# A change to a kernel

A Trainium2 kernel in raw Bass. Each change is traced through the code before it is run; then its result is given, and at the end why.

## The inputs

From the reference program:

~~~python
kernel_name = 'mk_conv_seq_d2_conv_nhwc128_r4_c4fa64'
~~~

The reference program's inputs, by name, type and shape:

~~~text
x: float32 [1, 64, 64, 32]
L0_conv_tm_ln_in_w: float32 [2, 32]
L0_conv_tm_ln_in_b: float32 [2, 32]
L0_conv_tm_ap_w: float32 [2, 32, 32]
L0_conv_tm_ap_b: float32 [2, 32]
L0_conv_tm_ag_w: float32 [2, 32, 32]
L0_conv_tm_ag_b: float32 [2, 32]
L0_conv_tm_bp_w: float32 [2, 32, 32]
L0_conv_tm_bp_b: float32 [2, 32]
L0_conv_tm_bg_w: float32 [2, 32, 32]
L0_conv_tm_bg_b: float32 [2, 32]
L0_conv_tm_g_w: float32 [2, 32, 32]
L0_conv_tm_g_b: float32 [2, 32]
L0_conv_tm_lnout_w: float32 [2, 32]
L0_conv_tm_lnout_b: float32 [2, 32]
L0_conv_tm_zo_w: float32 [2, 32, 32]
L0_conv_tm_zo_b: float32 [2, 32]
L0_conv_ta_ln_w: float32 [2, 32]
L0_conv_ta_ln_b: float32 [2, 32]
L0_conv_ta_q_w: float32 [2, 32, 128]
L0_conv_ta_k_w: float32 [2, 32, 128]
L0_conv_ta_v_w: float32 [2, 32, 128]
L0_conv_ta_b_w: float32 [2, 32, 4]
L0_conv_ta_g_w: float32 [2, 32, 128]
L0_conv_ta_g_b: float32 [2, 128]
L0_conv_ta_o_w: float32 [2, 128, 32]
L0_conv_ta_o_b: float32 [2, 32]
L0_conv_pt_ln_w: float32 [32]
L0_conv_pt_ln_b: float32 [32]
L0_conv_pt_1_w: float32 [32, 128]
L0_conv_pt_1_b: float32 [128]
L0_conv_pt_2_w: float32 [128, 32]
L0_conv_pt_2_b: float32 [32]
L1_conv_w1: float32 [32, 8]
L1_conv_b1: float32 [8]
L1_conv_gamma: float32 [8]
L1_conv_beta: float32 [8]
L1_conv_mean: float32 [8]
L1_conv_var: float32 [8]
L1_conv_w2: float32 [8, 200]
L1_conv_b2: float32 [200]
~~~

## The kernel

This version passes the check below. Parts that the changes do not touch are left out, as marked.

~~~python
from contextlib import ExitStack
import concourse.bass as bass
from concourse import mybir
ALU = mybir.AluOpType
ACT = mybir.ActivationFunctionType
F32 = mybir.dt.float32
F32R = mybir.dt.float32r
AX_X = mybir.AxisListType.X
N = 64
C = 32
GB = 128 // C
RB = N // GB
F = RB * N
HALF = F // 2
HB = RB // 2
H = 4
CH = C // 2
TAPS = 25
KS = 5
PAD = KS // 2
G8 = 8
PW = N + 2 * PAD
PH = RB + 2 * PAD
VEC = {}
# ... lines 25 to 30 left out
           "tm0_gb", "tm1_gb", "ta0_gb", "ta1_gb",
           "eps5", "eps5x16", "eps3", "mask_g0", "mask_g1", "lo_z", "lo_w", "lo_q", "lo_pair", "lo_row"):
    VEC[_n] = len(VEC)
VEC["b2"] = len(VEC)
NVEC = VEC["b2"] + TAPS
TAW = 2 * 128 + GB * H + C
CONST = ("center", "mean", "ident", "bdscale", "pair")
def build_program(nc, z_rows, z_cols, vecs, consts, selrow, tm_w, tm_rows, ta_w, ta_qk, pt_w, inv_w1, inv_w2, out):
    with ExitStack() as ctx:
        def sb(name, cols, dt=F32, parts=128):
            return ctx.enter_context(nc.sbuf_tensor(name, [parts, cols], dt))
        signals = {}
        NORMS = ("tm0_ln", "tm0_lng", "tm0_lno", "tm1_ln", "tm1_lno", "ta0_ln", "ta1_ln", "pt_ln")
        RAISES = {"abproj": 8, "abtanh": 8, "ab": 8, "t": 4, "tB_act": 1, "tB_dve": 1, "bhi": 1, "braw": 32, "bias_hop": 16,
                  "yproj": 8, "y_act": 4, "y_dve": 4, "fill": 16, "fill_act": 16, "opened": 8, "xhi": 1, "xlo": 1, "xstacked": 16 * GB * 4}
        RAISES.update({k: 16 for k in ("scores", "max", "shifted", "exp", "sum", "rinv", "probs", "ptrans", "PT", "av", "avout", "og")})
        def shared(name):
            for norm in NORMS:
                if name == norm + "_xn":
                    return "ln_xn", 2 * [n for n in NORMS if n not in LN_BIAS_FOLDED].index(norm)
                if name.startswith(norm + "_"):
                    return "ln_" + name[len(norm) + 1:], 2 * NORMS.index(norm)
            for kind in ("tm", "ta"):
                if name[:2] == kind and name[2] in "01" and name[3] == "_":
                    return kind + name[3:], int(name[2]) * RAISES.get(name[4:], 2)
            return name, 0
        def sig(name):
            name = shared(name)[0]
            if name not in signals:
                signals[name] = ctx.enter_context(nc.semaphore(name))
            return signals[name]
        def at(name, count):
            return shared(name)[1] + count
        psum = ctx.enter_context(nc.psum_tensor("psum", [128, 8 * HALF], F32))
        bank = [psum[:, i * HALF:(i + 1) * HALF] for i in range(8)]
# ... lines 66 to 74 left out
        def V(name):
            return vec[:, VEC[name]:VEC[name] + 1]
        def K(name):
            i = CONST.index(name)
            return cst[:, 128 * i:128 * i + 128]
# ... lines 80 to 90 left out
        Y = sb("Y", H * F)
        xbd = sb("xbd", RB * 128)
        vals = sb("vals", 8 * HALF)
        gth = sb("gth", GB * F)
        og = sb("og", GB * F)
# ... lines 96 to 100 left out
        rinv = sb("rinv", 16 * 8)
        NE = 4
        soft = sb("soft", 8 * HALF)
        E_ = [soft[:, i * HALF:(i + 1) * HALF] for i in range(NE)]
        PN = [soft[:, i * HALF:(i + 1) * HALF] for i in (4, 5)]
        PT = [soft[:, i * HALF:(i + 1) * HALF] for i in (6, 7)]
# ... lines 107 to 111 left out
        gateR = sb("gateR", F)
# ... lines 113 to 121 left out
        brow = y[0:16, :]
        avout = [y[:, i * 256:(i + 1) * 256] for i in range(2)]
        z1T = sb("z1T", F)
        z1R = sb("z1R", F)
        z2R = sb("z2R", F)
        z2T, z4T, z3T = z0R, z0T, z1R
        perm = [vals[:, 0:F], vals[:, F:2 * F], gate]
        arrive = [vals[:, 2 * F:3 * F], vals[:, 3 * F:4 * F], z1T]
        qk = soft[0:32, 0:2 * 2 * H * 128]
        rowraw = gate[0:2, :]
        rowhi = th[0:2, :].bitcast(F32R)
        ivw2raw = gth[:, 0:TAPS * 128]
        w2hi = Y[:, 0:TAPS * 128].bitcast(F32R)
        hid = [og[:, i * HALF:(i + 1) * HALF] for i in range(8)]
        xpad = soft[:, 0:PH * PW]
        zr = og[:, 2 * F:3 * F]
        zhi = og[:, 3 * F:4 * F].bitcast(F32R)
        zst = sb("zst", F, F32R)
        NPROD, NSUM = 8, 4
        prod = [gth[:, i * F:(i + 1) * F] for i in range(4)] + [vals[:, i * F:(i + 1) * F] for i in range(4)]
        psums = [lnroom[:, i * F:(i + 1) * F] for i in range(NSUM)]
        res = Y[:, 0:F]
        hop = [nc.dram_tensor(f"hop{i}", (128, F), F32, kind="Internal").ap() for i in range(3)]
        bias_hop = [nc.dram_tensor(f"bias_hop{i}", (GB * H, F), F32, kind="Internal").ap() for i in range(2)]
        def half(buf, ch):
            return buf[:, ch * HALF:(ch + 1) * HALF]
        def raw_cols(ap):
            return ap.rearrange("p (n r g) -> p n g r", n=HB, g=GB)
        def sorted_cols(ap):
            return ap.rearrange("p (n g r) -> p n g r", n=HB, g=GB)
        xpad_v = xpad[:, :].rearrange("p (a b) -> p a b", b=PW)
        def window(ch, dr, dn):
            r0 = PAD + HB * ch + dr
            return xpad_v[:, r0:r0 + HB, PAD + dn:PAD + dn + N]
        def rows8(ap):
            return ap.rearrange("p (a b) -> p a b", b=N)
        TILES = 16
        LAG_P, LAG_A = 3, 4
        def tile_of(t):
            return t // 8, 2 * (t % 8)
        YBANKS = ((2, 3, 6, 7), (0, 1, 4, 5))
        FILL_STEPS = ((), (), (), ("v0", "g0"), ("v1", "g2"), ("v2",), ("v3", "g1"), ("v4", "g3"), ("v5",),
                      ("v6", "g4"), ("v7", "g6"), ("g5",), ("g7",))
        OUT_PARTS = {True: ((0, 2, 0, RB, 8), (2, GB, 0, HB, 12), (2, GB, HB, RB, TILES)),
                     False: ((0, 2, 0, HB, 4), (0, 2, HB, RB, 8), (2, GB, 0, HB, 12), (2, GB, HB, RB, TILES))}
        OUT_STEPS = {True: (16, 18, None), False: (16, 17, 18, None)}
        FILL = [k for step in FILL_STEPS for k in step]
        def filled(kind):
            return FILL.index(kind) + 1
        def opened(kind):
            return [k for k in FILL if k[0] == "g"].index(kind) + 1
        TAP_ORDER = sorted(range(TAPS), key=lambda p: (p % KS != PAD, p))
        HEAD_SINGLES, PAIRS = 1, 12
        SUMS = [(i,) for i in range(HEAD_SINGLES)]
        SUMS += [(HEAD_SINGLES + 2 * i, HEAD_SINGLES + 2 * i + 1) for i in range(PAIRS)]
        SUMS += [(i,) for i in range(HEAD_SINGLES + 2 * PAIRS, TAPS)]
        def term_of(tap):
            return [tap in taps for taps in SUMS].index(True)
        def kern_banks(i):
            return psum[:, (2 + 2 * (i % 3)) * HALF:(4 + 2 * (i % 3)) * HALF]
        WARM_START, WARM_LN, WARM_HOP, WARM_HEAD = 3, 5, 4, 2
        WARM_TAIL, WARM_END = (0, 0, 0, 0), 2
        WARM_STEP = [1 if t in (3, 4, 5) else 0 for t in range(TILES + LAG_P)]
        WARM_TRIANGLE, WARM_KERNEL = 2, 6
        LN = {
            "tm0_ln": (z0R, x, 0, (0, 1), (2, 3), "tm0_lnin", "eps5"),
            "tm0_lng": (z0T, xg, 1, (0, 1), (2, 3), "tm0_lnin", "eps5"),
            "tm0_lno": (tB, y, 0, (6, 7), (4, 5), "tm0_lnout", "eps5x16"),
            "tm1_ln": (upd, x, 0, (0, 1), (2, 3), "tm1_lnin", "eps5"),
            "tm1_lno": (tB, y, 0, (0, 1), (4, 5), "tm1_lnout", "eps5x16"),
            "ta0_ln": (upd, x, 0, (0, 1), (2, 3), "ta0_ln", "eps5"),
            "ta1_ln": (z3T, x, 0, (0, 1), (2, 3), "ta1_ln", "eps5"),
            "pt_ln": (z4T, x, 0, (0, 1), (2, 3), "pt", "eps5"),
        }
        LN_OF_SUM = ("tm1_ln", "ta0_ln")
        LN_BIAS_FOLDED = ("tm0_lno", "tm1_lno", "pt_ln")
        block = ctx.enter_context(nc.Block())
        @block.sync
        def _(sp):
# ... lines 201 to 207 left out
            def relayout(i, name):
                sp.wait_ge(sig(f"{name}_permuted"), at(f"{name}_permuted", 1))
                sp.dma_start(hop[i][:, :], perm[i][:, :]).then_inc(sig(f"{name}_hop"), 16)
                sp.wait_ge(sig(f"{name}_hop"), at(f"{name}_hop", 16))
                for g in range(GB):
                    sp.dma_start(arrive[i][g * C:(g + 1) * C, :].rearrange("c (s f) -> c s f", s=GB),
                                 hop[i][:, g * RB * RB:(g + 1) * RB * RB].rearrange("(s c) f -> c s f", s=GB),
                                 ).then_inc(sig(f"{name}_arrived"), 16)
# ... lines 216 to 218 left out
            def stack(st, parts, blocks=range(GB)):
                for part in parts:
                    src, ready = (xhi, "xhi") if part < 2 else (xlo, "xlo")
                    sp.wait_ge(sig(f"{st}_{ready}"), at(f"{st}_{ready}", 1))
                    for g in blocks:
                        sp.dma_start(xstack[part * C:(part + 1) * C, g * F:(g + 1) * F].bitcast(F32),
                                     src[g * C:(g + 1) * C, :].bitcast(F32)).then_inc(sig(f"{st}_xstacked"), 16)
            def attention(st, s):
                stack(st, (0,), (0, 1))
                sp.wait_ge(sig(f"{st}_brow"), at(f"{st}_brow", 2))
                sp.dma_start(bias_hop[s][:, :], brow).then_inc(sig(f"{st}_bias_hop"), 16)
                stack(st, (0,), (2, 3))
                sp.wait_ge(sig(f"{st}_bias_hop"), at(f"{st}_bias_hop", 16))
                for part in range(2):
                    sp.dma_start(braw[part * N:(part + 1) * N, :].rearrange("q (h k) -> q h k", h=H),
                                 bias_hop[s].rearrange("(h g) (r k) -> (g r) h k", h=H, k=N)).then_inc(sig(f"{st}_braw"), 16)
                stack(st, (1, 2, 3))
# ... lines 236 to 245 left out
        def _(pool):
# ... lines 247 to 253 left out
            def permute(i, name, src, ready):
                pool.wait_ge(sig(ready), at(ready, 2))
                pool.tensor_copy(perm[i][:, :].rearrange("p (g n r) -> p r g n", g=GB, n=RB),
                                 src[:, :].rearrange("p (r g n) -> p r g n", g=GB, n=RB)).then_inc(sig(f"{name}_permuted"), 1)
            def settle(i, name, dst, is_gate=False):
                pool.wait_ge(sig(f"{name}_arrived"), at(f"{name}_arrived", 16 * GB))
                src = arrive[i][:, :].rearrange("p (s r n) -> p r s n", s=GB, n=RB)
                dst = dst[:, :].rearrange("p (r s n) -> p r s n", s=GB, n=RB)
                if is_gate:
                    op = pool.tensor_scalar(dst, src, 0.5, 0.5, ALU.mult, ALU.add)
                else:
                    op = pool.tensor_copy(dst, src)
                op.then_inc(sig(f"{name}_settled"), 1)
            permute(0, "z1", z1T, "tm0_z")
            permute(1, "gate1", th, "tm1_gtanh")
            settle(0, "z1", z1R)
            settle(1, "gate1", gateR, is_gate=True)
            def attention(st):
                for t in range(TILES + LAG_A):
                    if t < TILES:
                        pool.wait_ge(sig(f"{st}_rinv"), at(f"{st}_rinv", t + 1))
                        if t >= 2:
                            pool.wait_ge(sig(f"{st}_ptrans"), at(f"{st}_ptrans", t - 1))
                        pool.tensor_tensor(
                            PN[t % 2][:, :].rearrange("p (a k) -> p a k", k=N),
                            E_[t % NE][:, :].rearrange("p (a k) -> p a k", k=N),
                            rinv[:, 8 * t:8 * t + 8].unsqueeze(2).broadcast_to([128, 8, N]), ALU.mult,
                        ).then_inc(sig(f"{st}_probs"), 1)
                    if t >= LAG_A:
                        u = t - LAG_A
                        gp, r = tile_of(u)
                        pos = slice(r * N, (r + 2) * N)
                        pair = slice(2 * gp, 2 * gp + 2)
                        pool.wait_ge(sig(f"{st}_opened"), at(f"{st}_opened", opened(f"g{2 * (2 * gp + 1) + r // HB}")))
                        pool.wait_ge(sig(f"{st}_avout"), at(f"{st}_avout", u + 1))
                        pool.tensor_tensor(
                            og[:, :].rearrange("p (g f) -> p g f", g=GB)[:, pair, pos],
                            gth[:, :].rearrange("p (g f) -> p g f", g=GB)[:, pair, pos],
                            avout[u % 2][:, :].rearrange("p (g f) -> p g f", g=2), ALU.mult).then_inc(sig(f"{st}_og"), 1)
            permute(2, "z2", z2R, "tm1_z")
            settle(2, "z2", z2T)
            attention("ta0")
            attention("ta1")
            pool.wait_ge(sig("ta1_probs"), at("ta1_probs", TILES))
            pool.memset(xpad[:, :], 0.0).then_inc(sig("xpad_zero"), 1)
            for i in range(PAIRS):
# ... lines 300 to 305 left out
        def _(act):
            def squares(name):
                src, dst, sset, cb, vb, w, eps = LN[name]
                for ch in range(2):
                    act.wait_ge(sig(f"{name}_centered"), at(f"{name}_centered", ch + 1))
                    nc.scalar.activation(half(sq[sset], ch), bank[cb[ch]][:, :], ACT.Square).then_inc(sig(f"{name}_sq"), 1)
            def log_variance(name, ch):
                src, dst, sset, cb, vb, w, eps = LN[name]
                act.wait_ge(sig(f"{name}_var"), at(f"{name}_var", ch + 1))
                nc.scalar.activation(half(logv[sset], ch), bank[vb[ch]][:, :], ACT.Ln, bias=V(eps)).then_inc(sig(f"{name}_logv"), 1)
            def inverse_deviation(name, ch):
                sset = LN[name][2]
                act.wait_ge(sig(f"{name}_logv"), at(f"{name}_logv", ch + 1))
                nc.scalar.activation(half(rstd[sset], ch), half(logv[sset], ch), ACT.Exp, scale=-0.5).then_inc(sig(f"{name}_rstd"), 1)
            def deviations(name):
                for ch in range(2):
                    log_variance(name, ch)
                    inverse_deviation(name, ch)
            def layer_norm(name, then_tanh=True):
                nc.scalar.preload_act_table_set("natural_log_exp_and_others")
                squares(name)
                deviations(name)
                if then_tanh:
                    nc.scalar.preload_act_table_set("exp_and_others")
# ... lines 330 to 337 left out
            def ab_tanh(st, tiles):
                for u in tiles:
                    act.wait_ge(sig(f"{st}_abproj"), at(f"{st}_abproj", u + 1))
                    if u >= 2:
                        act.wait_ge(sig(f"{st}_ab"), at(f"{st}_ab", u - 1))
                    nc.scalar.activation(
                        abth[:, (u % 2) * 256:(u % 2) * 256 + 256].rearrange("p (g k) -> p g k", g=GB),
                        bank[4 + u % 4].rearrange("p (g k) -> p g k", g=GB)[:, :, 2 * C:4 * C],
                        ACT.Tanh, scale=0.5).then_inc(sig(f"{st}_abtanh"), 1)
            def gate_tanh(st, s):
                for ch in range(2):
                    act.wait_ge(sig(f"{st}_gproj"), at(f"{st}_gproj", ch + 1))
                    act.wait_ge(sig("halfgb"), at("halfgb", 1))
                    nc.scalar.activation(half(th, ch), bank[(2, 0)[s] + ch], ACT.Tanh, bias=halfgb[:, s:s + 1],
                                         scale=0.5).then_inc(sig(f"{st}_gtanh"), 1)
            def t_out(st):
                for b in (0, 2):
                    act.wait_ge(sig(f"{st}_t"), at(f"{st}_t", b + 1))
                    nc.scalar.activation(tP[:, :].rearrange("m (n g c) -> m c g n", g=GB, c=C)[:, 8 * b:8 * b + 8],
                                         bank[4 + b][0:64, :].rearrange("m (c g n) -> m c g n", c=8, g=GB),
                                         ACT.Copy).then_inc(sig(f"{st}_tP_act"), 1)
            def t_back(st):
                act.wait_ge(sig(f"{st}_ttr"), at(f"{st}_ttr", 1))
                nc.scalar.activation(sorted_cols(half(tB, 0)), raw_cols(bank[2][:, :]), ACT.Copy).then_inc(sig(f"{st}_tB_act"), 1)
# ... lines 362 to 379 left out
            def attention(st, s):
                layer_norm(f"{st}_ln")
                for ch in range(2):
                    act.wait_ge(sig(f"{st}_bproj"), at(f"{st}_bproj", ch + 1))
                    nc.scalar.activation(brow[:, ch * HALF:(ch + 1) * HALF], bank[4 + ch][0:16, :],
                                         ACT.Copy).then_inc(sig(f"{st}_brow"), 1)
                for ch in range(2):
                    for h in (0, 2):
                        act.wait_ge(sig(f"{st}_yproj"), at(f"{st}_yproj", 4 * ch + h + 1))
                        nc.scalar.activation(half(Y[:, h * F:(h + 1) * F], ch), bank[YBANKS[ch][h]],
                                             ACT.Copy).then_inc(sig(f"{st}_y_act"), 1)
                def fill(kind):
                    n = int(kind[1])
                    act.wait_ge(sig(f"{st}_fill"), at(f"{st}_fill", filled(kind)))
                    src = bank[6 + FILL.index(kind) % 2]
                    if kind[0] == "g":
                        op = nc.scalar.activation(gth[:, n * HALF:(n + 1) * HALF], src, ACT.Tanh,
                                                  bias=halfgb[:, 2 + s:3 + s], scale=0.5)
                    else:
                        op = nc.scalar.activation(vals[:, n * HALF:(n + 1) * HALF], src, ACT.Copy)
                    op.then_inc(sig(f"{st}_fill_act"), 1)
                def values_out(u):
                    act.wait_ge(sig(f"{st}_av"), at(f"{st}_av", u + 1))
                    if u >= 2:
                        act.wait_ge(sig(f"{st}_og"), at(f"{st}_og", u - 1))
                    nc.scalar.activation(
                        avout[u % 2][:, :].rearrange("p (g a q) -> p a g q", g=2, a=2),
                        psum[:, 4 * HALF:6 * HALF].rearrange("p (a f) -> p a f", a=2)[:, :, 0:128].rearrange("p a (g q) -> p a g q", g=2),
                        ACT.Copy).then_inc(sig(f"{st}_avout"), 1)
                def transposed_out(u):
                    act.wait_ge(sig(f"{st}_ptrans"), at(f"{st}_ptrans", u + 1))
                    if u >= 2:
                        act.wait_ge(sig(f"{st}_av"), at(f"{st}_av", u - 1))
                    nc.scalar.activation(PT[u % 2], bank[2 + u % 2], ACT.Copy).then_inc(sig(f"{st}_PT"), 1)
                for t in range(TILES + LAG_A):
                    if t < len(FILL_STEPS):
                        for kind in FILL_STEPS[t]:
                            fill(kind)
                    if LAG_P <= t < TILES + LAG_P:
                        transposed_out(t - LAG_P)
                    if t < TILES:
                        act.wait_ge(sig(f"{st}_shifted"), at(f"{st}_shifted", t + 1))
                        nc.scalar.activation(E_[t % NE], E_[t % NE], ACT.Exp).then_inc(sig(f"{st}_exp"), 1)
                    if t >= LAG_A:
                        values_out(t - LAG_A)
            attention("ta0", 0)
            attention("ta1", 1)
            layer_norm("pt_ln", False)
            act.wait_ge(sig("folded"), 1)
            for n in range(0, 8, 2):
                act.wait_ge(sig("pt_hproj"), at("pt_hproj", n + 1))
                nc.scalar.activation(hid[n], bank[4 + n % 4], ACT.Relu, bias=folded[:, 2:3]).then_inc(sig("pt_hact"), 1)
            act.wait_ge(sig("bn_ready"), at("bn_ready", 1))
            for ch in range(2):
                act.wait_ge(sig("inv_zproj"), at("inv_zproj", ch + 1))
                nc.scalar.activation(half(zr, ch), bank[2 + ch][:, :], ACT.Relu, bias=bnscale[:, 3:4],
                                     scale=bnscale[:, 2:3]).then_inc(sig("inv_zr"), 1)
            for ch in range(2):
                act.wait_ge(sig("inv_acc"), len(SUMS))
                nc.scalar.activation(half(res, ch), bank[ch][:, :], ACT.Copy).then_inc(sig("inv_result"), 1)
        @block.vector
        def _(dve):
            def layer_norm(name):
                src, dst, sset, cb, vb, w, eps = LN[name]
                if name in LN_BIAS_FOLDED:
                    for ch in range(2):
                        dve.wait_ge(sig(f"{name}_rstd"), at(f"{name}_rstd", ch + 1))
                        nc.vector.scalar_tensor_tensor(half(dst, ch), bank[cb[ch]], V(w + "_w"), half(rstd[sset], ch),
                                                       ALU.mult, ALU.mult).then_inc(sig(f"{name}_x"), 1)
                    return
                for ch in range(2):
                    dve.wait_ge(sig(f"{name}_rstd"), at(f"{name}_rstd", ch + 1))
                    nc.vector.tensor_tensor(half(xn[sset], ch), bank[cb[ch]][:, :], half(rstd[sset], ch),
                                            ALU.mult).then_inc(sig(f"{name}_xn"), 1)
                    dve.wait_ge(sig(f"{name}_xn"), at(f"{name}_xn", ch + 1))
                    nc.vector.tensor_scalar(half(dst, ch), half(xn[sset], ch), V(w + "_w"), V(w + "_b"),
                                            ALU.mult, ALU.add).then_inc(sig(f"{name}_x"), 1)
            nc.vector.memset(sq[0][:, 0:256], 0.0).then_inc(sig("blank"), 1)
            dve.wait_ge(sig("in_vec"), at("in_vec", 16))
            nc.vector.tensor_scalar(halfgb[:, :], vec[:, VEC["tm0_gb"]:VEC["tm0_gb"] + 4], 0.5, None, ALU.mult).then_inc(sig("halfgb"), 1)
            dve.wait_ge(sig("in_rows"), at("in_rows", 32))
            nc.vector.tensor_copy(selr[:, :], selraw[:, :]).then_inc(sig("rows_ready"), 1)
            nc.vector.tensor_copy(rowhi[:, :], rowraw[:, :]).then_inc(sig("rows_hi"), 1)
            dve.wait_ge(sig("rows_hi"), at("rows_hi", 1))
            nc.vector.scalar_tensor_tensor(rows[:, :], rowhi.bitcast(F32), V("lo_row")[0:2, :], rowraw[:, :],
                                           ALU.mult, ALU.add).then_inc(sig("rows_ready"), 1)
            layer_norm("tm0_ln")
            dve.wait_ge(sig("in_const"), at("in_const", 16))
            nc.vector.tensor_copy(pairr[:, :], K("pair")).then_inc(sig("pair_ready"), 1)
            for s in range(2):
                dve.wait_ge(sig("qk_product"), at("qk_product", s + 1))
                nc.vector.tensor_tensor(wyh[:, s * 512:(s + 1) * 512].rearrange("p (h m) -> p h m", h=H),
                                        bank[6 + s][:, :].rearrange("p (h m) -> p h m", h=H),
                                        K("bdscale").unsqueeze(1).broadcast_to([128, H, 128]), ALU.mult).then_inc(sig("wyh_ready"), 1)
            def involution_weights():
                dve.wait_ge(sig("in_ivw2"), at("in_ivw2", 16))
                nc.vector.tensor_copy(w2hi, ivw2raw).then_inc(sig("w2_hi"), 1)
            def other_weights():
                dve.wait_ge(sig("w2_hi"), at("w2_hi", 1))
                nc.vector.scalar_tensor_tensor(w2s[:, :], w2hi.bitcast(F32), V("lo_w"), ivw2raw,
                                               ALU.mult, ALU.add).then_inc(sig("w2_ready"), 1)
            def attention_weights():
                dve.wait_ge(sig("in_taw"), at("in_taw", 16))
                for s in range(2):
                    nc.vector.tensor_scalar(wohalf[:, s * C:(s + 1) * C], taw[:, s * TAW + 272:s * TAW + 304], 0.5, None,
                                            ALU.mult).then_inc(sig("wo_ready"), 1)
                nc.vector.tensor_copy(wvghi.rearrange("p (s m) -> p s m", s=2),
                                      taw[:, :].rearrange("p (s m) -> p s m", s=2)[:, :, 0:256]).then_inc(sig("wvg_hi"), 1)
                dve.wait_ge(sig("wvg_hi"), at("wvg_hi", 1))
                nc.vector.scalar_tensor_tensor(wvg[:, :].rearrange("p (s m) -> p s m", s=2),
                                               wvghi.bitcast(F32).rearrange("p (s m) -> p s m", s=2), V("lo_q"),
                                               taw[:, :].rearrange("p (s m) -> p s m", s=2)[:, :, 0:256],
                                               ALU.mult, ALU.add).then_inc(sig("wvg_ready"), 1)
                dve.wait_ge(sig("bn_a"), at("bn_a", 1))
                nc.vector.tensor_tensor(bnscale[:, 2:3], bnscale[:, 1:2], V("bn_gamma"), ALU.mult).then_inc(sig("bn_b"), 1)
                nc.vector.tensor_tensor(bnscale[:, 0:1], V("bn_b1"), V("bn_mean"), ALU.subtract).then_inc(sig("bn_b"), 1)
                dve.wait_ge(sig("bn_b"), at("bn_b", 2))
                nc.vector.scalar_tensor_tensor(bnscale[:, 3:4], bnscale[:, 0:1], bnscale[:, 2:3], V("bn_beta"),
                                               ALU.mult, ALU.add).then_inc(sig("bn_ready"), 1)
            def ab_product(st):
                for u in range(8):
                    dve.wait_ge(sig(f"{st}_abtanh"), at(f"{st}_abtanh", u + 1))
                    for i2 in range(2):
                        for ch in range(2):
                            src = slice(64 * i2, 64 * i2 + 64)
                            last = nc.vector.scalar_tensor_tensor(
                                ab[64 * ch:64 * ch + 64, (2 * u + i2) * 128:(2 * u + i2 + 1) * 128].rearrange("p (g k) -> p g k", g=GB),
                                abth[src, (u % 2) * 256:(u % 2) * 256 + 256].rearrange("p (g k) -> p g k", g=GB)[:, :, C * ch:C * ch + C], 1.0,
                                bank[4 + u % 4][src, :].rearrange("p (g k) -> p g k", g=GB)[:, :, C * ch:C * ch + C],
                                ALU.add, ALU.mult)
                    last.then_inc(sig(f"{st}_ab"), 1)
            def tm_rest(st, s, g, zres, znew, others, weights):
                for b in (1, 3):
# ... lines 513 to 521 left out
                if st == "tm0":
# ... lines 523 to 525 left out
                    for ch in range(2):
                        dve.wait_ge(sig("tm0_gtanh"), at("tm0_gtanh", ch + 1))
                        nc.vector.tensor_scalar(half(gate, ch), half(th, ch), 0.5, 0.5, ALU.mult, ALU.add).then_inc(sig("tm0_gate"), 1)
                    dve.wait_ge(sig("tm0_gate"), 2)
                dve.wait_ge(sig("folded"), 1)
# ... lines 531 to 534 left out
                for ch in range(2):
                    dve.wait_ge(sig(f"{st}_zo"), at(f"{st}_zo", ch + 1))
                    nc.vector.scalar_tensor_tensor(half(upd, ch), bank[6 + ch][:, :], folded[:, s:s + 1], half(g, ch),
                                                   ALU.add, ALU.mult).then_inc(sig(f"{st}_upd"), 1)
                for ch in range(2):
                    dve.wait_ge(sig(f"{st}_upd"), at(f"{st}_upd", ch + 1))
# ... lines 541 to 546 left out
            def attention(st, s, zres, znew, others, z_steps):
                layer_norm(f"{st}_ln")
                def residual(ch):
                    for name in others:
                        dve.wait_ge(sig(name), at(name, 1))
                    dve.wait_ge(sig(f"{st}_oproj"), at(f"{st}_oproj", ch + 1))
                    nc.vector.scalar_tensor_tensor(half(znew, ch), bank[6 + ch], V(f"{st}_ob"), half(zres, ch),
                                                   ALU.add, ALU.add).then_inc(sig(f"{st}_z"), 1)
                dve.wait_ge(sig(f"{st}_ln_x"), at(f"{st}_ln_x", 2))
                nc.vector.tensor_copy(xhi, x[:, :]).then_inc(sig(f"{st}_xhi"), 1)
                dve.wait_ge(sig(f"{st}_xhi"), at(f"{st}_xhi", 1))
                nc.vector.tensor_tensor(xlo, x[:, :], xhi.bitcast(F32), ALU.subtract).then_inc(sig(f"{st}_xlo"), 1)
                xb = xbd[:, :].rearrange("p (r a q) -> p r a q", a=2, q=N)
                for g2 in range(2):
                    nc.vector.tensor_scalar(xb[:, :, g2, :], rows8(x[:, :]), V(f"mask_g{g2}"), None,
                                            ALU.mult).then_inc(sig(f"{st}_xbd"), 1)
                for ch in range(2):
                    for h in (1, 3):
                        dve.wait_ge(sig(f"{st}_yproj"), at(f"{st}_yproj", 4 * ch + h + 1))
                        nc.vector.tensor_copy(half(Y[:, h * F:(h + 1) * F], ch), bank[YBANKS[ch][h]]).then_inc(sig(f"{st}_y_dve"), 1)
                dve.wait_ge(sig(f"{st}_braw"), at(f"{st}_braw", 32))
                nc.vector.tensor_copy(bhi[:, :], braw[:, :]).then_inc(sig(f"{st}_bhi"), 1)
                dve.wait_ge(sig(f"{st}_bhi"), at(f"{st}_bhi", 1))
                for again in range(2):
                    nc.vector.scalar_tensor_tensor(bst[:, :].rearrange("p (h a k) -> p h a k", h=H, a=2)[:, :, again, :],
                                                   bhi[:, :].bitcast(F32).rearrange("p (h k) -> p h k", h=H), V("lo_pair"),
                                                   braw[:, :].rearrange("p (h k) -> p h k", h=H), ALU.mult, ALU.add).then_inc(sig(f"{st}_bst"), 1)
                for t in range(TILES + LAG_A):
                    if t < TILES:
                        sc = bank[t % 2].rearrange("p (a k) -> p a k", k=N)
                        dve.wait_ge(sig(f"{st}_scores"), at(f"{st}_scores", t + 1))
                        nc.vector.tensor_reduce(mx[:, 8 * t:8 * t + 8], sc, AX_X, ALU.max).then_inc(sig(f"{st}_max"), 1)
                        dve.wait_ge(sig(f"{st}_max"), at(f"{st}_max", t + 1))
                        if t >= NE:
                            dve.wait_ge(sig(f"{st}_probs"), at(f"{st}_probs", t - NE + 1))
                        nc.vector.tensor_tensor(E_[t % NE].rearrange("p (a k) -> p a k", k=N), sc,
                                                mx[:, 8 * t:8 * t + 8].unsqueeze(2).broadcast_to([128, 8, N]),
                                                ALU.subtract).then_inc(sig(f"{st}_shifted"), 1)
                    if 1 <= t <= TILES:
                        u = t - 1
                        dve.wait_ge(sig(f"{st}_exp"), at(f"{st}_exp", u + 1))
                        nc.vector.tensor_reduce(rsum[:, 8 * u:8 * u + 8], E_[u % NE].rearrange("p (a k) -> p a k", k=N),
                                                AX_X, ALU.add).then_inc(sig(f"{st}_sum"), 1)
                        dve.wait_ge(sig(f"{st}_sum"), at(f"{st}_sum", u + 1))
                        nc.vector.reciprocal(rinv[:, 8 * u:8 * u + 8], rsum[:, 8 * u:8 * u + 8]).then_inc(sig(f"{st}_rinv"), 1)
                    for kind in FILL_STEPS[t - 1] if 1 <= t <= len(FILL_STEPS) else ():
                        if kind[0] == "g":
                            n = int(kind[1])
                            dve.wait_ge(sig(f"{st}_fill_act"), at(f"{st}_fill_act", filled(kind)))
                            nc.vector.tensor_scalar(gth[:, n * HALF:(n + 1) * HALF], gth[:, n * HALF:(n + 1) * HALF], 1.0, None,
                                                    ALU.add).then_inc(sig(f"{st}_opened"), 1)
                    for ch in range(2):
                        if t == z_steps[ch]:
                            residual(ch)
            attention_weights()
            attention("ta0", 0, z2T, z3T, ("z2_settled",), (TILES + LAG_A - 1, TILES + LAG_A - 1))
            attention("ta1", 1, z3T, z4T, (), (TILES + LAG_A - 1, TILES + LAG_A - 1))
            layer_norm("pt_ln")
            def relu(n):
                dve.wait_ge(sig("pt_hproj"), at("pt_hproj", n + 1))
                nc.vector.tensor_scalar(hid[n], bank[4 + n % 4], folded[:, 2:3], 0.0, ALU.add, ALU.max).then_inc(sig("pt_hdve"), 1)
            def padded_result(ch):
                dve.wait_ge(sig("xpad_zero"), at("xpad_zero", 1))
                dve.wait_ge(sig("pt_hused"), at("pt_hused", ch + 1))
                nc.vector.scalar_tensor_tensor(window(ch, 0, 0), rows8(bank[ch][:, :]), V("pt_b2"), rows8(half(z4T, ch)),
                                               ALU.add, ALU.add).then_inc(sig("pt_z"), 1)
            for n in (1, 3):
# ... lines 614 to 618 left out
            for ch in range(2):
                dve.wait_ge(sig("inv_zr"), at("inv_zr", ch + 1))
                nc.vector.tensor_copy(half(zhi, ch), half(zr, ch)).then_inc(sig("inv_zhi"), 1)
                dve.wait_ge(sig("inv_zhi"), at("inv_zhi", ch + 1))
                nc.vector.scalar_tensor_tensor(half(zst, ch), half(zhi, ch).bitcast(F32), V("lo_z"), half(zr, ch),
                                               ALU.mult, ALU.add).then_inc(sig("inv_zst"), 1)
            for i, p in enumerate(TAP_ORDER):
                if p % KS != PAD:
# ... lines 627 to 636 left out
                nc.vector.scalar_tensor_tensor(rows8(prod[i % NPROD]), rows8(kern_banks(i)),
                                               vec[:, VEC["b2"] + p:VEC["b2"] + p + 1],
                                               xpad_v[:, p % KS:p % KS + RB, p // KS:p // KS + N],
                                               ALU.add, ALU.mult).then_inc(sig("inv_prod"), 1)
        @block.tensor
        def _(pe):
            mm = nc.tensor.matmul
            def keep_warm(b, n, operand=cst):
                for _ in range(n):
                    mm(bank[b][:, 0:256], operand[:, 0:128], operand[:, 0:256], start=True, stop=True, skip_group_check=True)
            def centre(name, waits):
                src, dst, sset, cb, vb, w, eps = LN[name]
                for ch in range(2):
                    for who, count in waits[ch]:
                        pe.wait_ge(sig(who), at(who, count))
                    mm(bank[cb[ch]], K("center"), half(src, ch), start=name not in LN_OF_SUM, stop=True,
                       skip_group_check=True).then_inc(sig(f"{name}_centered"), 1)
            def centre_residual(name, residual):
                for ch in range(2):
                    mm(bank[LN[name][3][ch]], K("center"), half(residual, ch), start=True, stop=False, skip_group_check=True)
            def variance(name):
                src, dst, sset, cb, vb, w, eps = LN[name]
                for ch in range(2):
                    pe.wait_ge(sig(f"{name}_sq"), at(f"{name}_sq", ch + 1))
                    mm(bank[vb[ch]], K("mean"), half(sq[sset], ch), start=True, stop=True).then_inc(sig(f"{name}_var"), 1)
            def layer_norm(name, waits, warm=None):
                centre(name, waits)
                variance(name)
                if warm is None:
                    warm = WARM_LN - 1 if name in LN_BIAS_FOLDED else WARM_LN
                keep_warm(2 if name.endswith("lno") else 4, warm)
# ... lines 668 to 673 left out
            for s in range(2):
                for h in range(H):
                    q0 = s * 1024 + h * 128
                    last = mm(bank[6 + s][:, h * 128:(h + 1) * 128], qk[:, q0:q0 + 128], qk[:, q0 + 512:q0 + 640], start=True, stop=True)
                last.then_inc(sig("qk_product"), 1)
            def ab_projections(st, s, tiles):
                pe.wait_ge(sig("rows_ready"), at("rows_ready", 2))
# ... lines 681 to 691 left out
            def gate_projection(st, s, src, src_name, b0):
                for ch in range(2):
                    pe.wait_ge(sig(src_name), at(src_name, ch + 1))
                    mm(bank[b0 + ch], tmw[:, s * 768 + 512:s * 768 + 640], half(src, ch), start=True, stop=True).then_inc(sig(f"{st}_gproj"), 1)
            def triangle(st, lhs_kind):
                pe.wait_ge(sig(f"{st}_ab"), at(f"{st}_ab", 8))
                for c in range(C):
                    hf, cc = c // CH, c % CH
                    kept = ab[64 * hf:64 * hf + 64, :].rearrange("p (m k) -> p m k", k=C)
                    moved = ab[64 * hf:64 * hf + 64, :].rearrange("p (r g k) -> p g r k", g=GB, k=C)
                    last = mm(bank[4 + c // 8][0:64, (c % 8) * N:(c % 8 + 1) * N].rearrange("p (g r) -> p g r", g=GB),
                              kept[:, :, lhs_kind * CH + cc], moved[:, :, :, (1 - lhs_kind) * CH + cc], start=True, stop=True)
                    if c % 8 == 7:
                        last.then_inc(sig(f"{st}_t"), 1)
# ... lines 706 to 728 left out
            def in_gap():
                gate_projection("tm0", 0, xg, "tm0_lng_x", 2)
                pe.wait_ge(sig("in_ptw"), at("in_ptw", 16))
                for s in range(2):
                    mm(bank[0][:, s:s + 1], tmw[:, s * 768 + 640:s * 768 + 768], V(f"tm{s}_lnout_b"), start=True, stop=True,
                       skip_group_check=True)
                mm(bank[0][:, 2:3], ptw[0:C, 0:128], V("pt_b")[0:C, :], start=True, stop=True,
                   skip_group_check=True).then_inc(sig("bias_products"), 1)
# ... lines 737 to 746 left out
            def attention(st, s, swap, ln_waits):
# ... lines 748 to 759 left out
                def fill(kind):
# ... lines 761 to 771 left out
                    else:
                        last = mm(b, wvg[:, s * 256 + 128:s * 256 + 256], xstack[:, n * HALF:(n + 1) * HALF], start=True, stop=True)
                    last.then_inc(sig(f"{st}_fill"), 1)
                pe.wait_ge(sig(f"{st}_y_act"), at(f"{st}_y_act", 4))
                pe.wait_ge(sig(f"{st}_y_dve"), at(f"{st}_y_dve", 4))
# ... lines 777 to 781 left out
                def out_projection(t):
# ... lines 783 to 786 left out
                    pe.wait_ge(sig("wo_ready"), at("wo_ready", 2))
                    pe.wait_ge(sig(f"{st}_og"), at(f"{st}_og", tiles))
                    pe.wait_ge(sig(f"{st}_fill_act"), at(f"{st}_fill_act", len(FILL)))
                    for ch in range(2):
# ... lines 791 to 800 left out
                        if g1 == GB and (t is None if swap else r0 == ch * HB):
                            last.then_inc(sig(f"{st}_oproj"), 1)
                for t in range(TILES + LAG_A):
                    if t < TILES:
# ... lines 805 to 809 left out
                        for i2 in range(2):
                            r = r0 + i2
                            last = mm(b.rearrange("p (h a k) -> p h a k", h=H, a=2)[:, :, i2, :],
                                      xbd[64 * gp:64 * gp + 64, r * 128:(r + 1) * 128],
                                      Y[64 * gp:64 * gp + 64, :].rearrange("p (h f) -> p h f", h=H)[:, :, r * N:(r + 1) * N],
                                      start=False, stop=True, skip_group_check=True)
                        last.then_inc(sig(f"{st}_scores"), 1)
                    if t < LAG_P:
                        keep_warm(4, WARM_HEAD)
# ... lines 819 to 821 left out
                    if LAG_P <= t < TILES + LAG_P:
# ... lines 823 to 827 left out
                        for k in range(4):
                            last = nc.tensor.transpose(bank[2 + u % 2][:, 128 * k:128 * k + 128],
                                                       PN[u % 2][:, 128 * k:128 * k + 128], K("ident"))
                        last.then_inc(sig(f"{st}_ptrans"), 1)
                    if t >= LAG_A:
                        u = t - LAG_A
                        gp, r0 = tile_of(u)
                        if t >= TILES:
                            pe.wait_ge(sig(f"{st}_shifted"), at(f"{st}_shifted", TILES))
                            keep_warm(0, WARM_TAIL[t - TILES])
                        pe.wait_ge(sig(f"{st}_PT"), at(f"{st}_PT", u + 1))
# ... lines 839 to 841 left out
                        for i2 in range(2):
                            for g2 in range(2):
                                for h in range(H):
# ... lines 845 to 847 left out
                                    last = mm(bank[4 + i2][C * h:C * h + C, o0:o0 + 64], vals[64 * i2:64 * i2 + 64, v0:v0 + C],
                                              PT[u % 2][64 * i2:64 * i2 + 64, p0:p0 + 64], start=True, stop=True, skip_group_check=True)
                        last.then_inc(sig(f"{st}_av"), 1)
                    out_projection(t)
                keep_warm(0, WARM_END)
# ... lines 853 to 857 left out
            def hidden(ns):
                for n in ns:
                    pe.wait_ge(sig("pt_ln_x"), at("pt_ln_x", n // 4 + 1))
                    if n >= 4:
                        pe.wait_ge(sig("pt_hdve" if n % 2 else "pt_hact"), (n - 4) // 2 + 1)
                    mm(bank[4 + n % 4], ptw[:, (n % 4) * 128:(n % 4 + 1) * 128], half(x, n // 4), start=True, stop=True,
                       ).then_inc(sig("pt_hproj"), 1)
            def second_layer(ch):
                pe.wait_ge(sig("pt_hact"), 2 * ch + 2)
                pe.wait_ge(sig("pt_hdve"), 2 * ch + 2)
                for g in range(GB):
                    last = mm(bank[ch][C * g:C * g + C, :], ptw[:, 512:512 + C], hid[4 * ch + g], start=True, stop=True,
                              skip_group_check=True)
                last.then_inc(sig("pt_hused"), 1)
            hidden((0, 1, 2, 3, 4))
            second_layer(0)
            hidden((5, 6, 7))
            keep_warm(3, 2)
            second_layer(1)
            pe.wait_ge(sig("in_ivw1"), at("in_ivw1", 16))
            for ch in range(2):
                pe.wait_ge(sig("pt_z"), at("pt_z", ch + 1))
                mm(rows8(bank[2 + ch][:, :]), ivw1[:, :], window(ch, 0, 0), start=True, stop=True).then_inc(sig("inv_zproj"), 1)
            keep_warm(4, WARM_KERNEL)
            pe.wait_ge(sig("w2_ready"), at("w2_ready", 1))
            pe.wait_ge(sig("inv_zr"), 2)
            LAG = 2
            kern = 0
            for j in range(len(SUMS) + LAG):
                while kern < TAPS and (j >= len(SUMS) or kern <= SUMS[j][-1]):
                    p = TAP_ORDER[kern]
                    if kern >= 3:
                        pe.wait_ge(sig("inv_prod"), kern - 2)
                    for ch in range(2):
                        pe.wait_ge(sig("inv_zst"), ch + 1)
                        last = mm(half(kern_banks(kern), ch), w2s[:, p * 128:(p + 1) * 128], half(zst, ch), start=True, stop=True)
                    last.then_inc(sig("inv_kern"), 1)
                    kern += 1
                if j < LAG:
# ... lines 897 to 904 left out
                for ch in range(2):
                    last = mm(bank[ch], K("ident"), half(term, ch), start=(j == LAG), stop=(j == len(SUMS) + LAG - 1))
                last.then_inc(sig("inv_acc"), 1)
def kernel(**inputs):
    import numpy as np
# ... lines 910 to 913 left out
    def blocked(m):
        return np.ascontiguousarray(m.reshape(GB, RB, N, C).transpose(0, 3, 1, 2).reshape(128, F))
    def diag(w):
        o = np.zeros((GB, C, GB, w.shape[1]), f4)
        for g in range(GB):
            o[g, :, g] = w
        return o.reshape(128, -1)
    def rep(v):
        return np.tile(v, (GB,) + (1,) * (v.ndim - 1))
    z = a["x"][0]
    vecs = np.zeros((128, NVEC), f4)
    def put(name, v):
        vecs[:, VEC[name]] = v
    def zparts(v):
        return np.tile(v, 128 // G8)
# ... lines 929 to 946 left out
    vecs[:, VEC["b2"]:VEC["b2"] + TAPS] = np.tile(a["inv_b2"].reshape(TAPS, G8).T, (128 // G8, 1))
    eye = np.eye(128, dtype=f4)
    mean = diag(np.full((C, C), 1.0 / C, f4))
    pair = (p[:, None] % N == p[None, :] % N).astype(f4)
# ... lines 951 to 954 left out
    for s in range(2):
        def columns(w):
            halves = [w[k][..., CH * ch:CH * ch + CH] for kinds in (("ap", "bp"), ("ag", "bg")) for ch in range(2) for k in kinds]
            return np.concatenate(halves, -1)
        tm_w.append(diag(columns({k: a[f"tm_{k}_w"][s] for k in ("ap", "bp", "ag", "bg")})))
        tm_w += [diag(a["tm_g_w"][s]), diag(a["tm_zo_w"][s])]
        row = np.tile(columns({k: a[f"tm_{k}_b"][s] for k in ("ap", "bp", "ag", "bg")}), GB)
        tm_rows.append(np.stack([row, row]))
    ta_w, ta_qk = [], []
    for s in range(2):
# ... lines 965 to 967 left out
        for k in ("ta_k_w", "ta_q_w"):
            w = a[k][s].reshape(C, H, C).transpose(2, 1, 0)
            ta_qk.append(np.tile(w[:, :, None, :], (1, 1, GB, 1)).reshape(C, H * 128))
# ... lines 971 to 986 left out
    for name, v in arrays.items():
        arrays[name] = np.ascontiguousarray(v)
        args.append(nc.dram_tensor(name, v.shape, F32, kind="ExternalInput").ap())
    args.append(nc.dram_tensor("result", (128, F), F32, kind="ExternalOutput").ap())
# ... lines 991 to 994 left out
~~~

## The check

Each version is built for the chip and then run in the instruction-level simulator with its race detector on. The run must end, and the outputs must be finite and agree with the reference within bounds. A version can fail by a data race, a semaphore race, a deadlock, NaN or inf, wrong values, a read of memory that it has not written, or a refusal by the build. The simulator fills memory that was never written with NaN and refuses most reads of bytes that still belong to an earlier tile.

## Change 1, to the kernel above

~~~diff
--- before.py
+++ after.py
@@ -43,7 +43,8 @@
         NORMS = ("tm0_ln", "tm0_lng", "tm0_lno", "tm1_ln", "tm1_lno", "ta0_ln", "ta1_ln", "pt_ln")
         RAISES = {"abproj": 8, "abtanh": 8, "ab": 8, "t": 4, "tB_act": 1, "tB_dve": 1, "bhi": 1, "braw": 32, "bias_hop": 16,
                   "yproj": 8, "y_act": 4, "y_dve": 4, "fill": 16, "fill_act": 16, "opened": 8, "xhi": 1, "xlo": 1, "xstacked": 16 * GB * 4}
-        RAISES.update({k: 16 for k in ("scores", "max", "shifted", "exp", "sum", "rinv", "probs", "ptrans", "PT", "av", "avout", "og")})
+        RAISES.update({k: 16 for k in ("scores", "max", "shifted", "exp", "sum", "rinv", "probs", "ptrans", "PT", "av", "og")})
+        RAISES["avout"] = 15
         def shared(name):
             for norm in NORMS:
                 if name == norm + "_xn":
@@ -182,7 +183,7 @@
         WARM_START, WARM_LN, WARM_HOP, WARM_HEAD = 3, 5, 4, 2
         WARM_TAIL, WARM_END = (0, 0, 0, 0), 2
         WARM_STEP = [1 if t in (3, 4, 5) else 0 for t in range(TILES + LAG_P)]
-        WARM_TRIANGLE, WARM_KERNEL = 2, 6
+        WARM_TRIANGLE, WARM_KERNEL = 2, 4
         LN = {
             "tm0_ln": (z0R, x, 0, (0, 1), (2, 3), "tm0_lnin", "eps5"),
             "tm0_lng": (z0T, xg, 1, (0, 1), (2, 3), "tm0_lnin", "eps5"),
@@ -279,7 +280,7 @@
                             E_[t % NE][:, :].rearrange("p (a k) -> p a k", k=N),
                             rinv[:, 8 * t:8 * t + 8].unsqueeze(2).broadcast_to([128, 8, N]), ALU.mult,
                         ).then_inc(sig(f"{st}_probs"), 1)
-                    if t >= LAG_A:
+                    if LAG_A <= t < TILES + LAG_A - 1:
                         u = t - LAG_A
                         gp, r = tile_of(u)
                         pos = slice(r * N, (r + 2) * N)
@@ -420,7 +421,7 @@
                     if t < TILES:
                         act.wait_ge(sig(f"{st}_shifted"), at(f"{st}_shifted", t + 1))
                         nc.scalar.activation(E_[t % NE], E_[t % NE], ACT.Exp).then_inc(sig(f"{st}_exp"), 1)
-                    if t >= LAG_A:
+                    if LAG_A <= t < TILES + LAG_A - 1:
                         values_out(t - LAG_A)
             attention("ta0", 0)
             attention("ta1", 1)
@@ -595,6 +596,18 @@
                             dve.wait_ge(sig(f"{st}_fill_act"), at(f"{st}_fill_act", filled(kind)))
                             nc.vector.tensor_scalar(gth[:, n * HALF:(n + 1) * HALF], gth[:, n * HALF:(n + 1) * HALF], 1.0, None,
                                                     ALU.add).then_inc(sig(f"{st}_opened"), 1)
+                    if t == TILES + LAG_A - 1:
+                        u = TILES - 1
+                        gp, r = tile_of(u)
+                        pair = slice(2 * gp, 2 * gp + 2)
+                        dve.wait_ge(sig(f"{st}_av"), at(f"{st}_av", TILES))
+                        for i2 in range(2):
+                            pos = slice((r + i2) * N, (r + i2 + 1) * N)
+                            last = nc.vector.tensor_tensor(
+                                og[:, :].rearrange("p (g f) -> p g f", g=GB)[:, pair, pos],
+                                gth[:, :].rearrange("p (g f) -> p g f", g=GB)[:, pair, pos],
+                                bank[4 + i2][:, 0:128].rearrange("p (g f) -> p g f", g=2), ALU.mult)
+                        last.then_inc(sig(f"{st}_og"), 1)
                     for ch in range(2):
                         if t == z_steps[ch]:
                             residual(ch)
@@ -872,10 +885,10 @@
             hidden((0, 1, 2, 3, 4))
             second_layer(0)
             hidden((5, 6, 7))
-            keep_warm(3, 2)
-            second_layer(1)
             pe.wait_ge(sig("in_ivw1"), at("in_ivw1", 16))
             for ch in range(2):
+                if ch == 1:
+                    second_layer(1)
                 pe.wait_ge(sig("pt_z"), at("pt_z", ch + 1))
                 mm(rows8(bank[2 + ch][:, :]), ivw1[:, :], window(ch, 0, 0), start=True, stop=True).then_inc(sig("inv_zproj"), 1)
             keep_warm(4, WARM_KERNEL)
~~~

### Trace

1. The diff in order.
 - `RAISES["avout"]` goes from 16 to 15, so `ta1_avout` is offset by 15 on the shared semaphore `ta_avout`. `og` keeps 16.
 - `WARM_KERNEL` goes from 6 to 4, so there are fewer filler matmuls into bank 4.
 - The GpSimd `og` product runs for u = 0..14 instead of 0..15.
 - ScalarE `values_out` runs for u = 0..14.
 - VectorE gains, at t = 19, a wait on `av` and two `tensor_tensor` products from `gth` and banks 4 and 5 into `og`, with one increment of `og`.
 - In the TensorE tail, `keep_warm(3, 2)` goes, and `second_layer(1)` moves after the first `inv_zproj` matmul and after the `in_ivw1` wait.

2. Semaphore totals. `avout` now rises 15 per stage: ta0 takes 1..15 and ta1 takes 16..30. `shared("ta1_avout")` gives 1 * 15, so ta1's u = 0 on GpSimd waits for 16, the first ta1 increment, and u = 14 waits for 30, the last. `og` rises 15 (GpSimd) + 1 (VectorE) = 16, so the ta1 offset of 16 still holds. In ta1, `values_out(2)` waits for 17, GpSimd's first ta1 product. The printed waits on `avout` are only GpSimd's `u + 1`, at most 15. Any TensorE wait on it sits among left-out lines and is not guessed at beyond step 4.

3. Are the shapes and values of the new product right? For u = 15, `tile_of` gives gp = 1, r = 14, so `pair` is 2:4. With i2 = 0, `pos` is 896:960; with i2 = 1 it is 960:1024, the end of F = 1024. Each operand is [128, 2, 64]. The old copy moved bank 4 + a, column g*64 + q, to avout position (g, a, q), and the product put it at block 2 + g, column (14 + a)*64 + q. The new code maps the same elements without the staging copy. Only one input is PSUM, which meets the Trainium skill's PSUM page (a VectorE instruction may take at most one tensor input from PSUM). Output and `gth` are fp32 SBUF at partition 0. The mapping is legal and exact.

4. Is the PSUM read ordered? VectorE waits for `av` at 16, attached to the last matmul of u = 15. Could ScalarE still be reading banks 4 and 5 for u = 14? `values_out` always reads columns 0:128 of both banks, so the matmuls of u must follow `values_out(u - 1)`; that wait belongs to left-out lines 839 to 841. They are unaltered, and for u = 15 the needed count is 15, which is still raised. After the read, which TensorE write reaches banks 4 or 5 next? The printed later ones are in ta1's stage or after it, all behind `out_projection(None)`, whose last part waits `og` at `tiles` = 16. That count includes the VectorE increment. `keep_warm(0, WARM_END)` uses bank 0. That wait orders the later writes.

5. `gth` was written by VectorE itself (`+1.0`), and the Trainium skill's VectorE page warns that its DRAIN does not make a same-engine read after write safe. The new block has no wait on `opened`. Tile 15 reads blocks 2 and 3 at columns 896:1024, thus g5 and g7. `opened("g7")` is 8, the last. GpSimd's product for u = 12 waits for `opened` at 8 (r = 8, so index 2*3 + 1 = 7). It then raises `og` to 13. `values_out(14)` waits `og` >= 13 and raises `avout` to 15, after which the u = 15 matmuls come, and VectorE waits for those. The chain covers g7, and g5 before it, through `dve.wait_ge(sig(f"{st}_av"), at(f"{st}_av", TILES))`.

6. Can a partial wait on `og` be met by the new increment in place of a GpSimd one? ScalarE's highest wait is 13, by `values_out(14)`, which precedes the u = 15 matmuls and so the VectorE increment. TensorE's partial waits are at 4, 8 and 12, at t <= 18, and the u = 15 matmuls are issued at t = 19 on the same engine. Only the wait at 16 remains, and it needs all 15 GpSimd increments and the VectorE one. GpSimd's fifteenth increment and VectorE's are not ordered with each other, so either may be the one that completes 16. Neither order lets the wait pass early. Elsewhere the kernel keeps one semaphore per engine (`y_act`, `y_dve`; `tB_act`, `tB_dve`), so this shared one is new. A checker that wants a single last raiser would object, but by the counts no wait is ambiguous.

7. The increment is on the second of two VectorE products. `ab_product` has the same form with four, in one queue that the Trainium skill calls strict FIFO for VectorE, so the last completion stands for both. The two write disjoint columns of `og`, and GpSimd's u = 14 product writes 768:896.

8. Deadlock at t = 19? VectorE waits for `av` 16; TensorE needs `PT` 16, from ScalarE at t = 18, which needs `ptrans` 16 and `av` 14; `probs` 16 needs `rinv` 16 from VectorE at t = 16. All come before VectorE's new wait. The residuals at t = 19 follow the new block, and `oproj` needs its increment, so program order is the right way round.

9. Waits dropped with the removed work. GpSimd no longer waits for `avout` 16 before `memset(xpad)`. `xpad` is `soft` columns 0:1360 (20 * 68), which is E_0..E_2; its readers are covered by `ta1_probs` 16. PN and PT start at column 2048 and are not touched. ScalarE's next write to `y` in ta1 (`brow`) follows the ta1 norm, which follows ta0's `oproj` and thus `og` 16, GpSimd's last avout read included.

10. Tail. New TensorE order: hidden 5, 6, 7; `in_ivw1`; `pt_z` 1; matmul to bank 2; `second_layer(1)` to bank 1; `pt_z` 2; matmul to bank 3. `padded_result(0)` needs `pt_hused` 1, raised by `second_layer(0)` earlier, and `xpad_zero`; it needs nothing of `second_layer(1)`. `padded_result(1)` waits for 2, raised before TensorE waits for `pt_z` 2. The relus need only `hproj`, which reaches 8 before the first new wait. Lines 614 to 618 are left out, but any order in them that served the old code has what it needs.

11. Banks in the tail: bank 1 was last read by VectorE for pt_ln; `hidden(4)` waits `pt_ln_x` 2. Bank 1 is written while ScalarE may read bank 2: different banks. The later filler in bank 4 follows `second_layer(1)`, whose `pt_hact` and `pt_hdve` waits at 4 end all reads of banks 4 to 7. Dropping the bank 3 filler and two bank 4 fillers removes no data.

12. Weighing: no fault follows from the printed lines. The riskiest new access is the VectorE read of banks 4 and 5, closed by the `av` wait before it and the `og` wait at 16 after it. The remaining doubt is two unordered raisers of `og`, whose only open wait needs their full sum. The forecast is a pass, with a semaphore race as the likeliest alternative.

Verdict before the run: it passes the check (chance of passing: 66 in 100).

### Result

The version failed with a data race.

~~~text
RaceCondition: Single-core race (core 0)
WRITE(og) without proper synchronization with prior op READ(og) which is PE instruction #1126, but this WRITE is only synchronized with PE instructions through #1125.
Prior Instruction I-3145 :  PE Matmult wait:S[pt_hdve]>=4 out=[dt.float32@psum_set+512:[[4096, 32], [1, 512]]] in=[dt.float32@og_set+2048:[[4096, 128], [1, 512]], dt.float32@ptw_set+512:[[544, 128], [1, 32]]] start_tensor_calc=True stop_tensor_calc=True tile_size=(128, 32) tile_position=(0, 0) 
Current Instruction I-901 : ACT Activation wait:S[inv_zproj]>=1 out=[dt.float32@og_set+2048:[[4096, 128], [1, 512]]] in=[dt.float32@psum_set+1024:[[4096, 128], [1, 512]], dt.float32@bnscale_set+3:[[4, 128], [1, 1]], dt.float32@bnscale_set+2:[[4, 128], [1, 1]], 0] func=ActivationFunctionType.Relu  update:S[inv_zr]++1
~~~

## Trying a fix

ScalarE's write of `og` from column 2048 (I-901, wait `inv_zproj` >= 1) is not ordered after TensorE instruction #1126 (I-3145), which reads those columns; TensorE is covered only through #1125. `hid[4]` is `og` 2048:2560, and `zr`, `og[:, 2 * F:3 * F]`, has the same half 0. `zr` half 1 is `hid[5]`; `zhi` is `hid[6]` and `hid[7]`. Moving `second_layer(1)` behind the first `inv_zproj` matmul lets that increment precede the reads of `hid[4]` to `hid[7]`. The repair tried here puts `zr`'s writes after `pt_hused` 2, raised by the last of those reads. A ScalarE wait supplies this and keeps the new TensorE order. `zhi`'s writes follow `inv_zr`, so the same wait covers them; `zst` is a separate buffer.

~~~diff
--- before.py
+++ after.py
@@ -432,4 +432,5 @@
                 nc.scalar.activation(hid[n], bank[4 + n % 4], ACT.Relu, bias=folded[:, 2:3]).then_inc(sig("pt_hact"), 1)
             act.wait_ge(sig("bn_ready"), at("bn_ready", 1))
+            act.wait_ge(sig("pt_hused"), at("pt_hused", 2))
             for ch in range(2):
                 act.wait_ge(sig("inv_zproj"), at("inv_zproj", ch + 1))
~~~

`pt_hused` 2 follows all eight reads of `hid`, so both `zr` writes, and `zhi` behind `inv_zr`, are safe. No deadlock arises: `second_layer(1)` needs `pt_hact` 4, which ScalarE raises before the new wait, and `pt_hdve` 4 and `pt_z` 1, which need nothing of `zr`. Both increments come from TensorE in order, so the count is not ambiguous. A later fault hidden by this stop, likely at a left-out wait, is the remaining risk. Chance of passing: 88 in 100.

The patched version passed the check.

The pass confirms that waiting for `pt_hused` 2 closes the reported race without a deadlock; it was not run on a chip. The patch cures the fault and keeps the early matmul, but gives up overlap between `half(zr, 0)` and `second_layer(1)`. Placing `zr` in `og[:, 0:F]` could keep it: `second_layer(0)` reads `hid[0]` and `hid[1]` before either `inv_zproj` increment. No run tested that.

## Why change 1 failed

The deciding rule, from code and message: a semaphore proves only work up to its increment. In the original kernel `second_layer(1)` preceded both `inv_zproj` matmuls on TensorE, so `inv_zproj` 1 also proved those reads finished.

The engines run independently, and unsynchronised access by two of them to the same memory is a real hazard, so a chip can read overwritten activations. Not run on a chip.

The trace in hindsight. Step 10 went wrong. It followed waits and banks: "`padded_result(0)` needs `pt_hused` 1 ... it needs nothing of `second_layer(1)`". That is true, but it stopped before ScalarE's next consumer, `zr`, and never listed the SBUF that `second_layer(1)` reads. It assumed a move on one queue was safe if every wait could still be met. The printed lines that define `hid` and `zr`, beside `act.wait_ge(sig("inv_zproj"), at("inv_zproj", ch + 1))`, showed the overlap.

Step 11 checked only PSUM for the same move, and step 12's "no fault follows from the printed lines" falls with it. The two raisers of `og` named there are still in the patched version, which passed: the one wait open to both needs their full sum, so it counts both increments. Step 9's columns and step 5's counts recount correctly.

To carry over. When work moves past a semaphore increment on its engine, list the buffers it reads and writes, with their aliases, and find every conflicting access on another engine gated by that increment. The increment no longer proves that the moved work has finished, so each such access needs its order from elsewhere.
